# A change to a kernel

A Trainium2 kernel in raw Bass. Each change is traced through the code before it is run; then its result is given, and at the end why.

## The inputs

From the reference program:

~~~python
kernel_name = 'mk_flamingo_gated_d1_seqx_r4_2fd0ee'
~~~

The reference program's inputs, by name, type and shape:

~~~text
x: float32 [4, 1024, 256]
ctx_768: float32 [4, 77, 192]
g_xattn: float32 [1]
g_ffn: float32 [1]
L0_xattn_Wq: float32 [256, 1024]
L0_xattn_Wk: float32 [192, 1024]
L0_xattn_Wv: float32 [192, 1024]
L0_xattn_Wo: float32 [1024, 256]
L0_xattn_bo: float32 [256]
L0_ffn_ln_w: float32 [256]
L0_ffn_ln_b: float32 [256]
L0_ffn_Wqkv: float32 [1536, 256]
L0_ffn_Wout_l: float32 [256, 512]
L0_ffn_rt_q: float32 [1, 256]
L0_ffn_rt_kv: float32 [1, 256]
L0_ffn_gamma: float32 [256]
L0_ffn_Wq: float32 [512, 256]
L0_ffn_Wkv: float32 [1024, 256]
L0_ffn_Wout_h: float32 [256, 512]
L0_ffn_null_kv: float32 [2, 8, 64]
L0_ffn_null_q: float32 [256]
~~~

## The kernel

This version passes the check below. Parts that the changes do not touch are left out, as marked.

~~~python
from contextlib import ExitStack
from math import log
import concourse.bass as bass
from concourse import mybir
F32 = mybir.dt.float32
F32R = mybir.dt.float32r
F16 = mybir.dt.float16
I32 = mybir.dt.int32
U32 = mybir.dt.uint32
ACT = mybir.ActivationFunctionType
ALU = mybir.AluOpType
AX_X = mybir.AxisListType.X
P = 128
B, N, C = 4, 1024, 256
CC = C // P
TB = N // P
NT = B * TB
EPS = 1e-5
XH, XD, M, XC = 16, 64, 77, 192
# ... lines 20 to 23 left out
KT = -(-S1 // P)
S1P = KT * P
PW = 2 * M
# ... lines 27 to 31 left out
H, DH, W = 8, 64, 64
HP = H // 2
IN = H * DH
SCALE = DH ** -0.5
NQ, NKV = 128, 256
# ... lines 37 to 43 left out
SEG = N * R // P
NEG = -1e9
SMALLEST = 87.33655
def flat(ap):
    return ap.rearrange("p a b -> p (a b)")
def cols(ap, m):
    return ap.rearrange("p (h o) -> p h o", o=1).to_broadcast([ap.shape[0], ap.shape[1], m])
class Space:
    def __init__(self, nc, stack, phase):
        self.nc, self.stack, self.phase = nc, stack, phase
    def sb(self, name, shape, dt=F32):
        return self.stack.enter_context(self.nc.sbuf_tensor(f"{self.phase}_{name}", shape, dt))
    def sem(self, name):
        return self.stack.enter_context(self.nc.semaphore(f"{self.phase}_{name}"))
def cross_attention(nc, k, ps, d):
    XR, MV, RS, ident, tg, sraw = k["XR"], k["MV"], k["RS"], k["ident"], k["tg"], k["sraw"]
    with ExitStack() as stack:
# ... lines 61 to 69 left out
        probs = s.sb("probs", [P, 4, S1P])
# ... lines 71 to 73 left out
        mx, sm, rc = s.sb("mx", [P, 2, XH]), s.sb("sm", [P, 2, XH]), s.sb("rc", [P, 2, XH])
# ... lines 75 to 82 left out
        banks_s, banks_p, bank_h, bank_o = ps[0:3], ps[3:6], ps[6], ps[7]
# ... lines 84 to 87 left out
        pool_once, vec_once, act_once = s.sem("pool_once"), s.sem("vec_once"), s.sem("act_once")
# ... lines 89 to 92 left out
        scored, max_made, exp_made = s.sem("scored"), s.sem("max_made"), s.sem("exp_made")
        recip_made, probs_made = s.sem("recip_made"), s.sem("probs_made")
        p_turned, phi_made, plo_made = s.sem("p_turned"), s.sem("phi_made"), s.sem("plo_made")
        pv_done, bias_added, x1_made = s.sem("pv_done"), s.sem("bias_added"), s.sem("x1_made")
# ... lines 97 to 161 left out
        def _(act):
# ... lines 163 to 200 left out
            def batch_row(b, last):
# ... lines 202 to 207 left out
                for t in range(TB + 2):
# ... lines 209 to 213 left out
                    if t < TB:
                        for j, (c0, c1) in enumerate(SCOLS):
# ... lines 216 to 221 left out
                            for hd in range(c0 // M, c1 // M):
                                at = slice(M * hd, M * (hd + 1))
                                ins = act.activation(probs[:, t % 4, at], banks_s[j][:, M * hd - c0:M * (hd + 1) - c0], ACT.Exp,
                                                     bias=mx[:, t % 2, hd:hd + 1], accum_out=sm[:, t % 2, hd:hd + 1])
# ... lines 226 to 236 left out
        def _(dve):
# ... lines 238 to 251 left out
            def low_u(b, t):
                for n in u_fills(t):
                    bank, hi, lo = u_group(n)
                    dve.wait_ge(u_hi, UN * b + n + 1)
                    dve.tensor_tensor(lo, bank, hi.bitcast(F32), ALU.subtract).then_inc(u_lo, 1)
            def low_g(b, n):
                bank, hi, lo = g_group(n)
# ... lines 259 to 279 left out
            def batch_row(b, last):
                for t in range(TB + 2):
# ... lines 282 to 287 left out
                    for j, (c0, c1) in enumerate(SCOLS):
# ... lines 289 to 293 left out
                        if j == 0 and t >= 2:
                            for q in range(3):
                                w = min(512, S1P - 512 * q)
                                at = slice(512 * q, 512 * q + w)
# ... lines 298 to 335 left out
                rows = slice(b * TB, (b + 1) * TB) if last else bass.ds(b * TB, TB)
# ... lines 337 to 345 left out
        def _(pe):
# ... lines 347 to 359 left out
            def make_g(b, n):
                bank, _, _ = g_group(n)
# ... lines 362 to 378 left out
            def batch_row(b, last):
                for t in range(TB + 2):
# ... lines 381 to 405 left out
                    for n in u_fills(t):
# ... lines 407 to 410 left out
                        bank, _, _ = u_group(n)
                        for j in range(2):
                            q = 2 * n + j
                            over = [p for p in range(XP) if PW * p < P * (q + 1) and PW * (p + 1) > P * q]
                            for p in over:
                                at = P - 1 + P * q - PW * p
# ... lines 417 to 437 left out
def rsqrt_step(dve, out, r, a, tmp, sem, n):
    dve.tensor_tensor(tmp[:], r[:], r[:], ALU.mult).then_inc(sem, 1)
    dve.wait_ge(sem, n + 1)
    dve.tensor_tensor(tmp[:], tmp[:], a[:], ALU.mult).then_inc(sem, 1)
    dve.wait_ge(sem, n + 2)
    dve.tensor_scalar(tmp[:], tmp[:], -0.5, 1.5, ALU.mult, ALU.add).then_inc(sem, 1)
    dve.wait_ge(sem, n + 3)
    dve.tensor_tensor(out[:], r[:], tmp[:], ALU.mult).then_inc(sem, 1)
# ... lines 446 to 448 left out
def windowed_attention(nc, k, ps, d):
    XR, MV, ident, tg, sraw, IDX, X = k["XR"], k["MV"], k["ident"], k["tg"], k["sraw"], k["IDX"], k["X"]
    with ExitStack() as stack:
# ... lines 452 to 460 stand in the diff
        OT = s.sb("OT", [P, HP * P])
        outb = s.sb("outb", [P, 2, C])
        null = s.sb("null", [P, C])
# ... lines 464 to 472 stand in the diff
        SM = s.sb("SM", [P, R * TB, 2])
        blocks = s.sb("blocks", [P, 3, P])
        fold = s.sb("fold", [P, SEG])
        rows = s.sb("rows", [P, 4])
        bits = s.sb("bits", [P, 16, 4], I32)
        smax, T, base, one, lnc, need, part, own_max, prefix = (s.sb(n, [P, 1]) for n in (
            "smax", "T", "base", "one", "lnc", "need", "part", "own_max", "prefix"))
# ... lines 480 to 485 left out
        k1, kk, lift, log_lift = (rows[:, n:n + 1] for n in range(4))
        inv_k, same, prior = blocks[:, 0], blocks[:, 1], blocks[:, 2]
        total = ps[7][:, C:C + 4]
        counts, found_ps, ranks_ps = ps[4][:, 0:4], ps[4][:, 16:16 + 2 * R], ps[5][:, 0:R * TB]
        r_loaded, turned, renewed, r_exp, parted, summed, ln_made = (s.sem(n) for n in (
            "r_loaded", "r_turned", "r_renewed", "r_exp", "r_parted", "r_summed", "r_ln"))
# ... lines 492 to 529 stand in the diff
            return range(GH + t * GH // 2, GH + (t + 1) * GH // 2)
        @block.sync
        def _(sp):
            sp.dma_start(rows[:], d["rows128"]).then_inc(r_loaded, 16)
            sp.dma_start(bits[:], d["bits128"]).then_inc(r_loaded, 16)
            sp.dma_start(blocks[:], d["blocks"]).then_inc(r_loaded, 16)
            sp.dma_start(fold[:], d["fold"]).then_inc(r_loaded, 16)
# ... lines 537 to 543 stand in the diff
            zv = d["z_rows"].rearrange("(t p) c -> p t c", p=P)
            ov = d["out"].rearrange("(t p) c -> p t c", p=P)
            def store(i):
                for j in range(2):
                    sp.wait_ge(z_made, 2 * i + j + 1)
                    sp.dma_start(zv[:, bass.ds(2 * i + j, 1)], XR[:, bass.ds(2 * i + j, 1)]).then_inc(z_stored, 16)
# ... lines 550 to 553 left out
            sp.wait_ge(qkv_mult, NG * B)
# ... lines 555 to 560 left out
            sp.wait_ge(z_stored, 16 * NT)
# ... lines 562 to 564 left out
        def _(pool):
            pool.memset(SM[:], 0.0).then_inc(pool_once, 1)
            pool.memset(Z[:], 0.0).then_inc(pool_once, 1)
            pool.memset(one[:], 1.0).then_inc(pool_once, 1)
            pool.memset(part4[:], 0.0).then_inc(pool_once, 1)
            pool.iota(ranks[:], pattern=[[1, P]], base=1, channel_multiplier=0,
# ... lines 571 to 628 stand in the diff
                        pool.wait_ge(x_gathered, 32 * t)
                    v = t - 3
                    if v >= 0:
# ... lines 632 to 634 left out
                        pool.tensor_tensor(outb[:, v % 2], flat(XR[:, bass.ds(i, 1)]), null[:], ALU.add).then_inc(out_made, 1)
# ... lines 636 to 640 left out
        def _(act):
            act.wait_ge(once, 3)
# ... lines 643 to 647 left out
            act.activation(S[:], ps[2][:, 0:SEG], ACT.Copy).then_inc(split, 1)
            def log_sum():
                act.activation(lnc[:], total[:, 0:1], ACT.Ln, scale=lift).then_inc(ln_made, 1)
            def renew(n):
                act.wait_ge(renewed, 3 * n)
                act.activation(Wt[:], D[:], ACT.Exp).then_inc(r_exp, 1)
            def high(b, t):
                act.wait_ge(yT_made, 2 * (b * TB + t) + 2)
                act.activation(ysplit[:, t // HB, 0, :, P * (t % HB):P * (t % HB + 1)], yT[:, t % 2], ACT.Copy).then_inc(yhi_made, 1)
            act.wait_ge(once, 17)
            act.activation(Wt[:], D[:], ACT.Exp).then_inc(r_exp, 1)
            for t in range(HB):
                high(0, t)
# ... lines 661 to 667 stand in the diff
                    bank = group_bank(n)
                    half, kind, m = GROUPS[n]
                    at = slice(512 * half, 512 * half + 512)
                    if kind == "v":
                        act.activation(V[:, HB * half + m], bank[:], ACT.Copy).then_inc(qkv_evac, 1)
# ... lines 673 to 699 stand in the diff
                    ahead = t == TB + 1 and not last
                    if ahead:
                        for m in range(3):
                            high(b + 1, m)
                    if u >= 0:
                        act.wait_ge(pv_done, b * TB + u + 1)
                        act.activation(OT[:], bank_v[:], ACT.Copy).then_inc(oT_made, 1)
# ... lines 707 to 724 left out
        def _(dve):
            def normalise(b, t):
                i = b * TB + t
                dve.tensor_scalar(y[:, t % 2], flat(XR[:, bass.ds(i, 1)]), MV[:, bass.ds(i, 1), 0],
                                  R2[:, bass.ds(i, 1)], ALU.subtract, ALU.mult).then_inc(y_made, 1)
            def scale_shift(b, t):
# ... lines 731 to 733 left out
                for c in range(CC):
                    dve.tensor_scalar(yT[:, t % 2, c], y_bank(t)[:, P * c:P * (c + 1)], wb[:, 0, c:c + 1],
                                      wb[:, 1, c:c + 1], ALU.mult, ALU.add).then_inc(yT_made, 1)
            def low(b, t):
                dve.wait_ge(yhi_made, b * TB + t + 1)
                at = slice(P * (t % HB), P * (t % HB + 1))
                dve.tensor_tensor(ysplit[:, t // HB, 1, :, at], yT[:, t % 2], ysplit[:, t // HB, 0, :, at].bitcast(F32),
                                  ALU.subtract).then_inc(ylo_made, 1)
            dve.tensor_scalar(LA[:, 1], MV[:, :, 1], EPS, EPS, ALU.add, ALU.mult).then_inc(once, 1)
# ... lines 743 to 749 stand in the diff
            dve.wait_ge(pool_once, 6)
            for half in range(2):
                at = slice(SEG * half, SEG * (half + 1))
                dve.tensor_tensor(SM[at, :, half].rearrange("p (j i) -> p j i", j=2), sraw[at],
                                  RS[at].rearrange("p (o i) -> p o i", o=1).to_broadcast([SEG, 2, NT]),
                                  ALU.mult).then_inc(once, 1)
# ... lines 756 to 759 left out
            dve.tensor_reduce(own_max[:], S[:], AX_X, ALU.max).then_inc(once, 1)
            dve.wait_ge(turned, 2)
            dve.tensor_reduce(maxes[:, 0:R], ps[4][0:1, 0:P].rearrange("p (r q) -> p r q", r=R), AX_X, ALU.max).then_inc(once, 1)
# ... lines 763 to 768 left out
            dve.tensor_tensor(base[:], T[:], smax[:], ALU.min).then_inc(once, 1)
            dve.wait_ge(once, 16)
            dve.tensor_scalar(D[:], S[:], base[:], CAP, ALU.subtract, ALU.min).then_inc(once, 1)
            def first_sum(n):
                dve.wait_ge(r_exp, n + 1)
                dve.tensor_scalar(J[:], Wt[:], one[:], None, ALU.min, ALU.add, accum_out=part[:]).then_inc(parted, 1)
            def next_sum(n):
                dve.wait_ge(summed, n + 1)
                dve.tensor_scalar(J[:], Wt[:], total[:, 0:1], None, ALU.min, ALU.add, accum_out=part[:]).then_inc(parted, 1)
            def renew(n):
                dve.wait_ge(ln_made, n)
                dve.scalar_tensor_tensor(T[:], lnc[:], log_lift, base[:], ALU.subtract, ALU.add).then_inc(renewed, 1)
                dve.wait_ge(renewed, 3 * n - 2)
# ... lines 782 to 788 stand in the diff
                    normalise(0, t + 2)
                if t == 0:
# ... lines 791 to 793 left out
            low(0, HB - 1)
            renew(1)
            def keys():
                dve.tensor_scalar(J[:], S[:], T[:], 0.0, ALU.subtract, ALU.min).then_inc(bit_step, 1)
                dve.wait_ge(bit_step, 1)
                dve.tensor_scalar(V_key[:], J[:], -1.0, SMALLEST, ALU.mult, ALU.min).then_inc(bit_step, 1)
# ... lines 800 to 832 left out
            def name_tokens():
# ... lines 834 to 839 left out
                dve.tensor_tensor(late[:], late[:], tokens, ALU.mult).then_inc(picked, 1)
                dve.wait_ge(picked, 12)
                dve.tensor_tensor(tk[:, :, :, 0], tokens, late[:], ALU.subtract).then_inc(picked, 1)
                dve.tensor_scalar(tk[:, :, :, 1], late[:], 0.0, None, ALU.add).then_inc(picked, 1)
                dve.wait_ge(picked, 14)
                for r in range(R):
                    if r >= 2:
                        dve.wait_ge(found, r - 1)
                    dve.tensor_tensor(hot[:, r % 2], cols(posT[:, r], P), ranks[:].rearrange("p (o n) -> p o n", o=1).to_broadcast([P, TB, P]),
                                      ALU.is_equal).then_inc(hot_made, 1)
                dve.wait_ge(found, R)
                for b in range(B):
                    dve.tensor_scalar(IDX[:, 3 * b:3 * b + 1], found_ps[:, 2 * b:2 * b + 1], float(N * b), None, ALU.add)
# ... lines 853 to 858 stand in the diff
                if stage == "bisect":
                    keys()
                if stage == "name":
                    rank()
                for t in range(HB, TB):
# ... lines 864 to 871 left out
                for t in range(TB + 3):
# ... lines 873 to 876 left out
                        next_sum(update_slot(b, t, 1))
                    if stage == "bisect" and t < TB:
# ... lines 879 to 901 stand in the diff
                        dve.tensor_tensor(hA[:], hA[:], k["xmv"][:, :, 1], ALU.max).then_inc(scale_step, 1)
                    ahead = t == TB + 1 and not last
# ... lines 904 to 909 left out
                    if v >= 0:
                        i = b * TB + v
# ... lines 912 to 917 stand in the diff
                    if ahead:
                        scale_shift(b + 1, 2)
# ... lines 920 to 925 left out
                    if stage == "bisect" and t < TB:
                        keep(2 * t)
# ... lines 928 to 937 stand in the diff
                        else:
                            renew(b * 2 + (t // HB + 2))
# ... lines 940 to 959 left out
        def _(pe):
# ... lines 961 to 987 left out
            def batch_row(b, stage, last=False):
                def slot(t, n):
# ... lines 990 to 992 left out
                        update(update_slot(b, t, n))
# ... lines 994 to 1001 stand in the diff
                    half, kind, m = GROUPS[n]
                    for q, (a, w, c) in enumerate(passes):
                        if kind == "v":
                            lhs, rhs = ysplit[:, half, a, c, P * m:P * (m + 1)], w[:, c, 2 * IN:3 * IN]
                        else:
                            f = IN * (kind == "k") + P * m
                            lhs, rhs = w[:, c, f:f + P], ysplit[:, half, a, c]
                        ins = pe.matmul(group_bank(n)[:], lhs, rhs, start=(q == 0), stop=(q == len(passes) - 1))
                    ins.then_inc(qkv_mult, 1)
# ... lines 1011 to 1017 left out
                    if stage == "name" and n == 5:
                        pe.wait_ge(picked, 9)
                        for half in range(2):
                            ins = pe.matmul(ranks_ps[SEG * half:SEG * (half + 1)], D[:], ident[:, half::2], start=True, stop=True)
                        ins.then_inc(turned, 1)
                    if stage == "name" and n in NAMED:
                        for r in NAMED[n]:
                            pe.wait_ge(hot_made, r + 1)
# ... lines 1026 to 1070 stand in the diff
                    ahead = t == TB + 1 and not last
                    if ahead:
                        turn(b + 1, 0)
                        turn(b + 1, 1)
                    if v >= 0:
                        i = b * TB + v
                        pe.wait_ge(oT_made, i + 1)
                        if v >= 1:
                            pe.wait_ge(z_made, i)
                        if stage == "descend" and t in (HB, TB):
                            pe.wait_ge(ln_made, b * 2 + (t // HB + 1))
                        if stage == "bisect" and t == TB:
                            pe.wait_ge(bit_step, 3 * TB * 2 + 3)
                        for p in range(HP):
                            ins = pe.matmul(bank_o[:, 0:C], OT[:, P * p:P * (p + 1)], WoT[:, p], start=(p == 0), stop=(p == HP - 1))
                        ins.then_inc(projected, 1)
                    if ahead:
# ... lines 1088 to 1102 stand in the diff
                    if t < TB:
                        slot(t, 2)
# ... lines 1105 to 1108 left out
def chosen_attention(nc, k, ps, d):
    ident, tg, IDX, X, mv, scl = k["ident"], k["tg"], k["IDX"], k["X"], k["xmv"], k["scl"]
    Wq, Wkv, Wo = k["hWq"], k["hWkv"], k["hWo"]
    with ExitStack() as stack:
        s = Space(nc, stack, "chosen")
        s.sb("weights", [P, 3 * CC * IN + HP * C])
        Z, out_rows = s.sb("Z", [P, B, C]), s.sb("out_rows", [P, B, C])
        gam = s.sb("gam", [P, CC])
        xn, xT = s.sb("xn", [P, 3, C]), s.sb("xT", [P, CC, 3 * P])
        QT, KD, V = s.sb("QT", [P, HP, P]), s.sb("KD", [P, HP, 2, NKV]), s.sb("V", [P, 2, IN])
        NK, nk, NV = s.sb("NK", [P, HP * H]), s.sb("nk", [P, HP]), s.sb("NV", [H, IN])
        E, e0 = s.sb("E", [P, H, NKV]), s.sb("e0", [P, H])
        mx, sm, rc = s.sb("mx", [P, H]), s.sb("sm", [P, H]), s.sb("rc", [P, H])
        pT, p0T, OT = s.sb("pT", [P, H, 2, P]), s.sb("p0T", [H, P]), s.sb("OT", [P, HP * P])
        null_ps, p0_ps = ps[7][:, 0:H], ps[7][0:H, P:2 * P]
        bank_v, bank_o = ps[0], ps[1]
# ... lines 1125 to 1128 left out
        loaded, null_loaded, z_gathered, scattered = (s.sem(n) for n in (
            "h_loaded", "null_loaded", "z_gathered", "scattered"))
        pool_once = s.sem("pool_once")
# ... lines 1132 to 1134 left out
        scored, max_made, shifted, exp_made = s.sem("scored"), s.sem("max_made"), s.sem("shifted"), s.sem("exp_made")
        sum_made, probs_made = s.sem("sum_made"), s.sem("probs_made")
        p_turned, pT_made, pv_done, oT_made = s.sem("p_turned"), s.sem("pT_made"), s.sem("pv_done"), s.sem("oT_made")
# ... lines 1138 to 1140 left out
        def _(sp):
# ... lines 1142 to 1147 left out
        def _(pool):
            def rows_of(g):
                return bass.IndirectOffsetOnAxis(ap=IDX[:, g:g + 1].bitcast(U32), axis=0)
            def normalise(b):
                at = slice(3 * b, 3 * b + 3)
# ... lines 1153 to 1172 left out
        def _(act):
            act.wait_ge(pool_once, 3)
            def queries_keys(n):
                act.wait_ge(q_mult, n + 1)
                act.activation(QT[:].rearrange("p k n -> p (k n)"), ps[6][:], ACT.Copy, scale=SCALE).then_inc(q_made, 1)
                for m in range(HP):
                    if m % 2 == 0:
                        act.wait_ge(k_mult, 2 * n + m // 2 + 1)
                    for j in range(2):
                        rows = slice(DH * j, DH * (j + 1))
                        act.activation(KD[rows, m, j], ps[4 + m // 2][rows, NKV * (m % 2):NKV * (m % 2 + 1)],
                                       ACT.Copy).then_inc(kd_made, 1)
            def batch_row(b, last):
                for half in range(2):
                    if half == 0:
                        act.wait_ge(max_made, 5 * b + 5)
                    for h in range(4 * half, 4 * half + 4):
                        ins = act.activation(E[:, h], ps[h // 2][:, NKV * (h % 2):NKV * (h % 2 + 1)], ACT.Exp,
                                             bias=mx[:, h:h + 1], accum_out=sm[:, h:h + 1])
# ... lines 1192 to 1207 left out
        def _(dve):
# ... lines 1209 to 1224 left out
            def batch_row(b, last):
                if not last:
                    scale_turned(b + 1)
                for p in range(HP):
                    dve.wait_ge(scored, 4 * b + p + 1)
                    dve.tensor_reduce(mx[:, 2 * p:2 * p + 2], ps[p][:].rearrange("p (h m) -> p h m", m=NKV), AX_X, ALU.max,
                                      negate=True).then_inc(max_made, 1)
# ... lines 1232 to 1235 left out
                for half in range(2):
                    at = slice(4 * half, 4 * half + 4)
# ... lines 1238 to 1252 left out
                rows = slice(b, b + 1) if last else bass.ds(b, 1)
# ... lines 1254 to 1261 left out
        def _(pe):
# ... lines 1263 to 1287 left out
            def batch_row(b, last):
# ... lines 1289 to 1301 left out
                for g in range(4):
# ... lines 1303 to 1312 left out
                    for q in range(4):
                        hh, kc = 2 * g + q // 2, q % 2
# ... lines 1315 to 1319 left out
                for p in range(HP):
                    for kc in range(3):
                        for j in range(2):
                            hh = 2 * p + j
# ... lines 1324 to 1340 left out
            pe.wait_ge(null_loaded, 16 * H)
# ... lines 1342 to 1345 left out
def build_program(nc, d):
    with ExitStack() as stack:
        s = Space(nc, stack, "all")
# ... lines 1349 to 1355 stand in the diff
            k["Wst"] = Space(nc, early, "window").sb("Wst", [P, CC, 3 * IN])
        cross_attention(nc, k, ps, d)
        k["X"], k["xmv"], k["scl"] = s.sb("X", [P, G, C]), s.sb("xmv", [P, G, 2]), s.sb("scl", [P, G])
        with ExitStack() as early:
            w = Space(nc, early, "chosen")
            k["hWq"], k["hWkv"], k["hWo"] = w.sb("Wq", [P, CC, IN]), w.sb("Wkv", [P, CC, 2 * IN]), w.sb("Wo", [P, HP, C])
        windowed_attention(nc, k, ps, d)
        chosen_attention(nc, k, ps, d)
def kernel(x, ctx_768, g_xattn, g_ffn, L0_xattn_Wq, L0_xattn_Wk, L0_xattn_Wv, L0_xattn_Wo, L0_xattn_bo,
# ... lines 1365 to 1377 left out
    arrays = {
# ... lines 1379 to 1387 left out
        "hWkvT": lay(np.reshape(L0_ffn_Wkv, (H, 2, DH, C)).transpose(3, 1, 0, 2).reshape(C, 2 * IN)),
        "hWoutT": lay(np.transpose(L0_ffn_Wout_h)),
        "null_k": lay(np.reshape(L0_ffn_null_kv[0], (HP, P)).T), "null_v": lay(L0_ffn_null_kv[1]), "null_q": lay(L0_ffn_null_q),
        "rows128": np.array([[log(N) - log(q * FETCH), q, 2.0 ** lift(q), lift(q) * log(2.0)] for q in ks for _ in range(P // R)], np.float32),
        "bits128": np.array([[[0, 1 << 30, 1 << 30, 1 << 30]] + [[j << i for j in range(4)] for i in range(28, -1, -2)]] * P, np.int32),
# ... lines 1393 to 1399 stand in the diff
    d["out"] = nc.dram_tensor("out", (B * N, C), F32, kind="ExternalOutput").ap()
    build_program(nc, d)
    r = run_bass_kernel_spmd(nc, [arrays], core_ids=[0])
    return r.results[0]["out"].reshape(B, N, C)
~~~

## The check

Each version is built for the chip and then run in the instruction-level simulator with its race detector on. The run must end, and the outputs must be finite and agree with the reference within bounds. A version can fail by a data race, a semaphore race, a deadlock, NaN or inf, wrong values, a read of memory that it has not written, or a refusal by the build. The simulator fills memory that was never written with NaN and refuses most reads of bytes that still belong to an earlier tile. The race detector takes semaphore waits and drains, with what follows from them, as order. Queue order serves between TensorE's matmuls and transposes, except in the row-tile case below; on another engine it does not order a compute instruction's write after an earlier compute instruction's read, whatever the distance. It also counts as data races, when nothing orders them, two engines on one PSUM bank and 32-partition quadrant, reads included; two matmuls from different row tiles of one tiling mode into one bank and quadrant; and two Pool instructions in which different Q7 cores both read or both write the same 16 partitions, the cores being counted from each operand's start partition. A wait on an engine's compute instruction covers its earlier compute instructions. Most reads of SBUF or PSUM bytes last written under another tensor's name are refused, padding included.

## Change 1, to the kernel above

~~~diff
--- before.py
+++ after.py
@@ -452,9 +452,9 @@
         s = Space(nc, stack, "window")
         Whi, Wlo = s.sb("Whi", [P, CC, 3 * IN], F32R), s.sb("Wlo", [P, CC, 3 * IN], F32R)
         QT = s.sb("QT", [P, HP, N])
-        KD = s.sb("KD", [P, HP, 2, N])
+        KT = s.sb("KT", [P, HP, N])
         V = s.sb("V", [P, TB, IN])
-        VX = s.sb("VX", [P, TB, IN])
+        VS = s.sb("VS", [P, TB, HP, DH])
         WoT = s.sb("WoT", [P, HP, C])
         y = s.sb("y", [P, 2, C])
         yT = s.sb("yT", [P, 2, CC, P])
@@ -464,9 +464,8 @@
         RR, LA, LB, LC = (s.sb(n, [P, 2, NT]) for n in ("RR", "wLA", "wLB", "wLC"))
         RS, R2 = RR[:, 0], RR[:, 1]
         wb = s.sb("wb", [P, 2, CC])
-        edge = s.sb("edge", [P, 2])
+        ones, masked = s.sb("ones", [P, W]), s.sb("masked", [P, W])
         mx, sm, rc = s.sb("wmx", [P, 2, H]), s.sb("wsm", [P, 2, H]), s.sb("wrc", [P, 2, H])
-        mxe = s.sb("wmxe", [P, H])
         bst = s.sb("wbst", [P, 2, 6])
         hA, hB, hC = (s.sb(n, [P, G]) for n in ("hA", "hB", "hC"))
         S, D, Wt, J, V_key, LT, EQ, Z = (s.sb(f"r{n}", [P, SEG]) for n in ("S", "D", "Wt", "J", "V", "LT", "EQ", "Z"))
@@ -492,38 +491,34 @@
         bit_step, compared, counted, picked, hot_made, found, idx_made, x_gathered = (s.sem(n) for n in (
             "r_bit", "r_compared", "r_counted", "r_picked", "r_hot", "r_found", "r_idx", "x_gathered"))
         Wst = k["Wst"]
-        with ExitStack() as early:
-            ysplit = Space(nc, early, "window").sb("ysplit", [P, 2, 2, CC, 4 * P], F32R)
-        probs = s.sb("wprobs", [P, 2, H, 2 * P])
-        E = s.sb("E", [P, 2, H, 3 * W])
-        with ExitStack() as early:
-            hot = Space(nc, early, "window").sb("hot", [P, 2, TB, P], F16)
-        pT = s.sb("wpT", [P, H, 2, P])
-        banks_s, bank_e, banks_p, bank_v, bank_o = ps[0:2], ps[2], ps[3:6], ps[6], ps[7]
+        ysplit = s.sb("ysplit", [P, 2, 2, CC, 4 * P], F32R)
+        E = s.sb("E", [P, 3, H, 3 * W])
+        hot = s.sb("hot", [P, 2, TB, P], F16)
+        pT, pTe = s.sb("wpT", [P, H, P]), s.sb("wpTe", [P, HP, P])
+        bank_v, bank_o = ps[6], ps[7]
         loaded, w_loaded, once, split = s.sem("w_loaded2"), s.sem("w_loaded3"), s.sem("w_once"), s.sem("w_split")
-        pool_once, z_stored, cleared = s.sem("w_pool"), s.sem("z_stored"), s.sem("w_cleared")
+        pool_once, z_stored = s.sem("w_pool"), s.sem("z_stored")
         hw_loaded, x_stats, wlo_made = s.sem("hw_loaded"), s.sem("x_stats"), s.sem("wlo_made")
         scale_step, lns = s.sem("w_scale_step"), s.sem("w_lns")
         out_stored = [s.sem("out_stored_0"), s.sem("out_stored_1")]
         y_made, y_turned, yT_made, yhi_made, ylo_made = (s.sem(n) for n in (
             "y_made", "y_turned", "yT_made", "yhi_made", "ylo_made"))
-        qkv_mult, qkv_evac, vx_made = s.sem("qkv_mult"), s.sem("qkv_evac"), s.sem("vx_made")
-        scored, max_made, max_joined, shifted, exp_made = (s.sem(n) for n in (
-            "w_scored", "w_max", "w_max_joined", "w_shifted", "w_exp"))
-        sum_made, recip_made, probs_made = s.sem("w_sum"), s.sem("w_recip"), s.sem("w_probs")
-        p_turned, pT_made, pv_done, oT_made = s.sem("w_p_turned"), s.sem("w_pT"), s.sem("w_pv"), s.sem("w_oT")
+        qkv_mult, qkv_evac, vs_made = s.sem("qkv_mult"), s.sem("qkv_evac"), s.sem("vs_made")
+        scored, max_made, exp_made = s.sem("w_scored"), s.sem("w_max"), s.sem("w_exp")
+        recip_made, probs_made = s.sem("w_recip"), s.sem("w_probs")
+        p_turned, pT_made, pTe_made = s.sem("w_p_turned"), s.sem("w_pT"), s.sem("w_pTe")
+        pv_done, oT_made = s.sem("w_pv"), s.sem("w_oT")
         projected, z_made, out_made = s.sem("w_projected"), s.sem("z_made"), s.sem("out_made")
         HB = TB // 2
         GROUPS = [(half, kind, m) for half in range(2) for kind in "qkv" for m in range(4)]
         NG, GH = len(GROUPS), len(GROUPS) // 2
-        NEV = NG + 2 * HP
         NAMED = {GH - 3: (0,), GH - 2: (1, 2), GH - 1: (3, 4), GH: (5, 6, 7)}
-        NVX = 2 * TB - 2
         block = stack.enter_context(nc.Block())
-        def evacs(n):
-            return sum(2 if kind == "k" else 1 for _, kind, _ in GROUPS[:n + 1])
         def group_bank(n):
-            return ps[n % 4] if n < GH else ps[3 + n % 4]
+            return ps[n % 4] if n < GH else ps[(6, 4, 5)[n % 3]]
+        def head_bank(h):
+            g, i, j = h // 4, h // 2 % 2, h % 2
+            return ps[g + 2 * j][:, 3 * W * i:3 * W * (i + 1)]
         def y_bank(t):
             return ps[t % 2] if t < HB else ps[6 + t % 2]
         def fills(t):
@@ -537,7 +532,6 @@
             sp.dma_start(null[:], d["null_q"].rearrange("(o n) -> o n", o=1).to_broadcast([P, C])).then_inc(loaded, 16)
             sp.dma_start(wb[:, 0], d["ln_w"]).then_inc(loaded, 16)
             sp.dma_start(wb[:, 1], d["ln_b"]).then_inc(loaded, 16)
-            sp.dma_start(edge[:], d["edge"]).then_inc(loaded, 16)
             sp.dma_start(WoT[:], d["WoutlT"].rearrange("(k p) n -> p k n", p=P)).then_inc(w_loaded, 16)
             for j in range(2):
                 sp.dma_start(outb[:, j], d["x"][0:P, :]).then_inc(out_stored[j], 16)
@@ -571,58 +565,26 @@
                       allow_small_or_imprecise_dtypes=True).then_inc(pool_once, 1)
             pool.iota(token[:], pattern=[[P, TB]], base=0, channel_multiplier=1,
                       allow_small_or_imprecise_dtypes=True).then_inc(pool_once, 1)
-            pool.memset(KD[:], 0.0).then_inc(pool_once, 1)
+            pool.memset(ones[:], 1.0).then_inc(pool_once, 1)
             pool.wait_ge(split, 3)
             pool.tensor_tensor(flat(Wlo[:]), flat(Wst[:]), flat(Whi[:]).bitcast(F32), ALU.subtract).then_inc(wlo_made, 1)
-            pool.memset(VX[:], 0.0).then_inc(pool_once, 1)
             pool.wait_ge(wlo_made, 1)
-            pool.wait_ge(loaded, 16 * 4)
+            pool.wait_ge(loaded, 16 * 3)
             pool.tensor_tensor(null[:], null[:], tg[:, 1:2].to_broadcast([P, C]), ALU.mult).then_inc(pool_once, 1)
-            pool.wait_ge(pool_once, 9)
+            pool.wait_ge(pool_once, 8)
             def gather(g):
                 if g == 0:
                     pool.wait_ge(idx_made, 1)
                 pool.indirect_dma_start(X[:, g], None, d["x1_rows"],
                                         bass.IndirectOffsetOnAxis(ap=IDX[:, g:g + 1].bitcast(U32), axis=0)).then_inc(x_gathered, 16)
-            def spread_values(b, half):
-                for m in range(HB):
-                    t = HB * half + m
-                    n = NVX * b + max(2 * t - 1, 0)
-                    pool.wait_ge(qkv_evac, NEV * b + evacs(GROUPS.index((half, "v", m))))
-                    if t >= 1:
-                        pool.wait_ge(vx_made, n)
-                        pool.tensor_tensor(VX[0:W, t - 1], V[0:W, t], Z[0:W, 0:1].to_broadcast([W, IN]), ALU.add).then_inc(vx_made, 1)
-                        n = n + 1
-                    if t < TB - 1:
-                        if t >= 1:
-                            pool.wait_ge(vx_made, n)
-                        pool.tensor_tensor(VX[W:P, t + 1], V[W:P, t], Z[W:P, 0:1].to_broadcast([W, IN]), ALU.add).then_inc(vx_made, 1)
-            def clear(b, half):
-                pool.wait_ge(vx_made, NVX * b + (2 * HB - 1 if half == 0 else NVX))
-                pool.wait_ge(qkv_mult, NG * b + GH * (half + 1))
-                zero = Z[:].rearrange("p (o n) -> p o n", o=1).to_broadcast([P, H, W])
-                pool.tensor_tensor(probs[0:W, half, :, P:P + W], zero[0:W], zero[0:W], ALU.mult).then_inc(cleared, 1)
-                pool.wait_ge(cleared, 4 * b + 2 * half + 1)
-                pool.tensor_tensor(probs[W:P, half, :, P + W:2 * P], zero[W:P], zero[W:P], ALU.mult).then_inc(cleared, 1)
-                pool.wait_ge(cleared, 4 * b + 2 * half + 2)
             def tiles(b, gathers):
                 for t in range(TB + 3):
-                    if t < 2:
-                        spread_values(b, t)
-                        clear(b, t)
                     if t < TB:
                         i = b * TB + t
-                        pool.wait_ge(recip_made, i + 1)
-                        if t >= 2:
-                            pool.wait_ge(p_turned, 4 * (i - 1))
-                        r = rc[:, t % 2]
-                        pool.tensor_tensor(probs[:, t % 2, :, 0:P], E[:, t % 2, :, 0:P], cols(r, P), ALU.mult).then_inc(probs_made, 1)
-                        pool.wait_ge(probs_made, 3 * i + 1)
-                        pool.tensor_tensor(probs[0:W, t % 2, :, P + W:2 * P], E[0:W, t % 2, :, P:3 * W],
-                                           cols(rc[0:W, t % 2], W), ALU.mult).then_inc(probs_made, 1)
-                        pool.tensor_tensor(probs[W:P, t % 2, :, P:P + W], E[W:P, t % 2, :, P:3 * W],
-                                           cols(rc[W:P, t % 2], W), ALU.mult).then_inc(probs_made, 1)
-                        pool.wait_ge(probs_made, 3 * i + 3)
+                        for g in range(2):
+                            pool.wait_ge(recip_made, 2 * i + g + 1)
+                            e = E[:, t % 3, 4 * g:4 * g + 4]
+                            pool.tensor_tensor(e, e, cols(rc[:, t % 2, 4 * g:4 * g + 4], 3 * W), ALU.mult).then_inc(probs_made, 1)
                     if gathers and 0 < t <= 3 * B // 2:
                         for g in (2 * t - 2, 2 * t - 1):
                             gather(g)
@@ -661,7 +623,6 @@
             act.wait_ge(summed, 1)
             log_sum()
             renew(1)
-            act.wait_ge(pool_once, 7)
             def batch_row(b, stage, last=False):
                 def out_of(n):
                     act.wait_ge(qkv_mult, NG * b + n + 1)
@@ -673,27 +634,34 @@
                     elif kind == "q":
                         act.activation(QT[:, m, at], bank[:], ACT.Copy, scale=SCALE).then_inc(qkv_evac, 1)
                     else:
-                        for j in range(2):
-                            rows = slice(DH * j, DH * (j + 1))
-                            act.activation(KD[rows, m, j, at], bank[rows, :], ACT.Copy).then_inc(qkv_evac, 1)
+                        act.activation(KT[:, m, at], bank[:], ACT.Copy).then_inc(qkv_evac, 1)
+                def weigh(t, g):
+                    i = b * TB + t
+                    act.wait_ge(max_made, 2 * i + g + 1)
+                    if g == 0 and t >= 3:
+                        act.wait_ge(p_turned, 3 * (i - 2))
+                    for h in range(4 * g, 4 * g + 4):
+                        ins = act.activation(E[:, t % 3, h], head_bank(h), ACT.Exp, bias=mx[:, t % 2, h:h + 1],
+                                             accum_out=sm[:, t % 2, h:h + 1])
+                    ins.then_inc(exp_made, 1)
                 for n in range(GH):
                     out_of(n)
                     if n >= 2 and n % 2 == 0 and n <= 8:
                         high(b, HB + n // 2 - 1)
                 for t in range(TB + 2):
                     u = t - 2
+                    if t < TB:
+                        weigh(t, 0)
                     if t < 2:
                         for n in fills(t)[0:HP]:
                             out_of(n)
                     if u >= 0:
-                        for g in range(4):
-                            n = 4 * u + g
-                            act.wait_ge(p_turned, 4 * TB * b + n + 1)
-                            act.activation(pT[:, 2 * g:2 * g + 2].rearrange("p h k n -> p (h k n)"), banks_p[n % 3][:],
+                        for g in range(2):
+                            act.wait_ge(p_turned, 3 * (b * TB + u) + g + 1)
+                            act.activation(pT[:, 4 * g:4 * g + 4].rearrange("p h n -> p (h n)"), ps[4 + g],
                                            ACT.Copy).then_inc(pT_made, 1)
                     if t < TB:
-                        act.wait_ge(shifted, b * TB + t + 1)
-                        act.activation(E[:, t % 2], E[:, t % 2], ACT.Exp).then_inc(exp_made, 1)
+                        weigh(t, 1)
                     if t < 2:
                         for n in fills(t)[HP:]:
                             out_of(n)
@@ -743,7 +711,7 @@
             dve.tensor_scalar(LA[:, 0], MV[:, :, 1], EPS, None, ALU.add).then_inc(once, 1)
             dve.wait_ge(once, 2)
             dve.tensor_tensor(LA[:, 1], LA[:, 1], MV[:, :, 1], ALU.add).then_inc(once, 1)
-            dve.memset(mxe[:], 0.0).then_inc(once, 1)
+            dve.memset(masked[:], NEG / W).then_inc(once, 1)
             dve.wait_ge(split, 2)
             dve.wait_ge(once, 4)
             rsqrt_step(dve, RR, LC, LA, LB, once, 4)
@@ -782,7 +750,7 @@
                 dve.tensor_tensor(base[:], T[:], smax[:], ALU.min).then_inc(renewed, 1)
                 dve.wait_ge(renewed, 3 * n - 1)
                 dve.tensor_scalar(D[:], S[:], base[:], CAP, ALU.subtract, ALU.min).then_inc(renewed, 1)
-            dve.wait_ge(loaded, 16 * 4)
+            dve.wait_ge(loaded, 16 * 3)
             for t in range(HB):
                 scale_shift(0, t)
                 if t + 2 < HB:
@@ -853,6 +821,13 @@
                     ins = dve.tensor_scalar(IDX[:, 3 * b + 1:3 * b + 3], found_ps[:, 2 * (B + b):2 * (B + b) + 2],
                                             float(N * b), None, ALU.add)
                 ins.then_inc(idx_made, 1)
+            def swap_values(b, half):
+                for m in range(HB):
+                    t = HB * half + m
+                    dve.wait_ge(qkv_evac, NG * b + GROUPS.index((half, "v", m)) + 1)
+                    for j in range(2):
+                        to, of = slice(W * j, W * (j + 1)), slice(W * (1 - j), W * (2 - j))
+                        dve.tensor_copy(VS[to, t], V[of, t].rearrange("p (x j n) -> p x j n", j=2, n=DH)[:, :, j]).then_inc(vs_made, 1)
             def batch_row(b, stage, last=False):
                 normalise(b, HB)
                 normalise(b, HB + 1)
@@ -879,23 +854,15 @@
                         compare(2 * t)
                     if t < TB:
                         i = b * TB + t
-                        dve.wait_ge(scored, i + 1)
-                        own = mx[:, t % 2]
-                        for j in range(2):
-                            dve.tensor_reduce(own[:, 4 * j:4 * j + 4], banks_s[j][:].rearrange("p (h m) -> p h m", m=P),
-                                              AX_X, ALU.max).then_inc(max_made, 1)
-                        dve.tensor_reduce(mxe[:], bank_e[:].rearrange("p (h m) -> p h m", m=W), AX_X, ALU.max).then_inc(max_made, 1)
-                        dve.wait_ge(max_made, 3 * i + 3)
-                        mask = edge[:, 0:1] if t == 0 else edge[:, 1:2] if t == TB - 1 else 0.0
-                        dve.scalar_tensor_tensor(own, mxe[:], mask, own, ALU.add, ALU.max).then_inc(max_joined, 1)
-                        dve.wait_ge(max_joined, i + 1)
-                        if t >= 2:
-                            dve.wait_ge(probs_made, 3 * (i - 1))
-                        for j in range(2):
-                            dve.tensor_tensor(E[:, t % 2, 4 * j:4 * j + 4, 0:P], banks_s[j][:].rearrange("p (h m) -> p h m", m=P),
-                                              cols(mx[:, t % 2, 4 * j:4 * j + 4], P), ALU.subtract)
-                        dve.scalar_tensor_tensor(E[:, t % 2, :, P:3 * W], bank_e[:].rearrange("p (h m) -> p h m", m=W), mask,
-                                                 cols(own, W), ALU.add, ALU.subtract).then_inc(shifted, 1)
+                        for g in range(2):
+                            dve.wait_ge(scored, 2 * i + g + 1)
+                            dve.tensor_reduce(mx[:, t % 2].rearrange("p (g i j) -> p g j i", i=2, j=2)[:, g],
+                                              k["psum"][:, g:g + 3:2, 0:6 * W].rearrange("p j (i m) -> p j i m", m=3 * W),
+                                              AX_X, ALU.max, negate=True).then_inc(max_made, 1)
+                    if t == 0:
+                        swap_values(b, 0)
+                    if t == 2:
+                        swap_values(b, 1)
                     if t == TB + 1 and last:
                         dve.tensor_scalar(hA[:], k["xmv"][:, :, 1], EPS, TINY, ALU.add, ALU.mult).then_inc(scale_step, 1)
                         dve.wait_ge(scale_step, 1)
@@ -912,6 +879,10 @@
                         xt = flat(XR[:, bass.ds(i, 1)])
                         dve.wait_ge(projected, i + 1)
                         dve.scalar_tensor_tensor(xt, bank_o[:, 0:C], tg[:, 1:2], xt, ALU.mult, ALU.add).then_inc(z_made, 1)
+                    if 0 <= t - 2 < TB:
+                        u = b * TB + t - 2
+                        dve.wait_ge(p_turned, 3 * (u + 1))
+                        dve.tensor_copy(flat(pTe[:]), ps[4]).then_inc(pTe_made, 1)
                     if t == TB and not last:
                         normalise(b + 1, 0)
                         normalise(b + 1, 1)
@@ -928,10 +899,12 @@
                         compare(2 * t + 1)
                     if t < TB:
                         i = b * TB + t
-                        dve.wait_ge(exp_made, i + 1)
-                        dve.tensor_reduce(sm[:, t % 2], E[:, t % 2], AX_X, ALU.add).then_inc(sum_made, 1)
-                        dve.wait_ge(sum_made, i + 1)
-                        dve.reciprocal(rc[:, t % 2], sm[:, t % 2]).then_inc(recip_made, 1)
+                        if t >= 2:
+                            dve.wait_ge(probs_made, 2 * (i - 1))
+                        for g in range(2):
+                            dve.wait_ge(exp_made, 2 * i + g + 1)
+                            at = slice(4 * g, 4 * g + 4)
+                            dve.reciprocal(rc[:, t % 2, at], sm[:, t % 2, at]).then_inc(recip_made, 1)
                     if stage == "descend" and t < TB:
                         if t % HB < HB - 1:
                             next_sum(update_slot(b, t, 3))
@@ -994,8 +967,10 @@
                     if stage == "bisect" and n >= 1:
                         count(2 * t + n - 1)
                 def project(n):
-                    if n >= 4:
-                        pe.wait_ge(qkv_evac, NEV * b + evacs(max(n - 4, GH - 1) if n >= GH else n - 4))
+                    if 4 <= n < GH:
+                        pe.wait_ge(qkv_evac, NG * b + n - 3)
+                    if n >= GH + 3:
+                        pe.wait_ge(qkv_evac, NG * b + n - 2)
                     if stage == "name" and n == GH + 1:
                         pe.wait_ge(idx_made, 1)
                     passes = [(a, w, c) for a, w in ((0, Whi), (0, Wlo), (1, Whi)) for c in range(CC)]
@@ -1026,45 +1001,51 @@
                             for t in range(TB):
                                 ins = pe.matmul(found_ps[:, 2 * r:2 * r + 2], hot[:, r % 2, t], tk[:, r, t], start=(t == 0), stop=(t == TB - 1))
                             ins.then_inc(found, 1)
+                def score(t, g):
+                    if t >= 1:
+                        pe.wait_ge(exp_made, 2 * (b * TB + t) - 1 + g)
+                    both = [(2 * g + i, i, j, slice(DH * j, DH * (j + 1))) for i in range(2) for j in range(2)]
+                    for p, i, j, rows in both:
+                        pe.matmul(ps[g + 2 * j][:, 3 * W * i:3 * W * i + P], QT[rows, p, P * t:P * (t + 1)],
+                                  KT[rows, p, P * t:P * (t + 1)], start=True, stop=True)
+                    for w, near in enumerate((2 * t - 1, 2 * t + 2)):
+                        for p, i, j, rows in both:
+                            out = ps[g + 2 * j][W * w:W * (w + 1), 3 * W * i + P:3 * W * (i + 1)]
+                            if 0 <= near < 2 * TB:
+                                ins = pe.matmul(out, QT[rows, p, P * t + W * w:P * t + W * (w + 1)],
+                                                KT[rows, p, W * near:W * (near + 1)], start=True, stop=True)
+                            else:
+                                ins = pe.matmul(out, ones[rows], masked[rows], start=True, stop=True)
+                    ins.then_inc(scored, 1)
                 pe.wait_ge(ylo_made, b * TB + HB)
                 for n in range(GH):
                     project(n)
                     if n % 2 == 1 and n < 8:
                         turn(b, HB + n // 2)
                 pe.wait_ge(ylo_made, b * TB + TB)
-                pe.wait_ge(qkv_evac, NEV * b + evacs(GH - 1))
+                pe.wait_ge(qkv_evac, NG * b + GH)
                 for t in range(TB + 3):
                     u, v = t - 2, t - 3
                     if t < TB:
-                        if t >= 1:
-                            pe.wait_ge(shifted, b * TB + t)
-                        for p in range(HP):
-                            pe.matmul(banks_s[p // 2][:, 2 * P * (p % 2):2 * P * (p % 2 + 1)], QT[:, p, P * t:P * (t + 1)],
-                                      KD[:, p, :, P * t:P * (t + 1)], start=True, stop=True)
+                        score(t, 0)
                         slot(t, 0)
-                        before, after = max(2 * t - 1, 0), min(2 * t + 2, 2 * TB - 1)
-                        for p in range(HP):
-                            for j, w in enumerate((before, after)):
-                                ins = pe.matmul(bank_e[W * j:W * (j + 1), 2 * W * p:2 * W * (p + 1)],
-                                                QT[:, p, P * t + W * j:P * t + W * (j + 1)],
-                                                KD[:, p, :, W * w:W * (w + 1)], start=True, stop=True)
-                        ins.then_inc(scored, 1)
+                        score(t, 1)
                     if t < 2:
                         for n in fills(t):
                             project(n)
                     if 0 <= u < TB:
                         i = b * TB + u
                         if u == 0:
-                            pe.wait_ge(qkv_evac, NEV * (b + 1))
-                        pe.wait_ge(probs_made, 3 * (i + 1))
-                        for g in range(4):
-                            n = 4 * u + g
-                            if n >= 3:
-                                pe.wait_ge(pT_made, 4 * TB * b + n - 2)
+                            pe.wait_ge(qkv_evac, NG * (b + 1))
+                        for g in range(2):
+                            pe.wait_ge(probs_made, 2 * i + g + 1)
+                            if u >= 1:
+                                if g == 0:
+                                    pe.wait_ge(pTe_made, i)
+                                else:
+                                    pe.wait_ge(pT_made, 2 * i)
                             for q in range(4):
-                                hh, kc = 2 * g + q // 2, q % 2
-                                ins = pe.transpose(banks_p[n % 3][:, P * q:P * (q + 1)],
-                                                   probs[:, u % 2, hh, P * kc:P * (kc + 1)], ident[:])
+                                ins = pe.transpose(ps[4 + g][:, P * q:P * (q + 1)], E[:, u % 3, 4 * g + q, 0:P], ident[:])
                             ins.then_inc(p_turned, 1)
                     if t < TB:
                         slot(t, 1)
@@ -1088,15 +1069,28 @@
                         turn(b + 1, 2)
                     if 0 <= u < TB:
                         i = b * TB + u
-                        pe.wait_ge(pT_made, 4 * (i + 1))
-                        pe.wait_ge(vx_made, NVX * b + min(2 * u + 2, NVX))
+                        pe.wait_ge(pT_made, 2 * i + 1)
                         for p in range(HP):
-                            for kc, val in enumerate((V, VX)):
-                                for j in range(2):
-                                    hh = 2 * p + j
-                                    ins = pe.matmul(bank_v[DH * j:DH * (j + 1), P * p:P * (p + 1)],
-                                                    val[:, u, DH * hh:DH * (hh + 1)], pT[:, hh, kc],
-                                                    start=(kc == 0), stop=(kc == 1))
+                            ins = pe.transpose(ps[4][:, P * p:P * (p + 1)], E[:, u % 3, 2 * p:2 * p + 2, P:3 * W], ident[:])
+                        ins.then_inc(p_turned, 1)
+                        pe.wait_ge(pT_made, 2 * (i + 1))
+                        for p in range(HP):
+                            for j in range(2):
+                                hh = 2 * p + j
+                                pe.matmul(bank_v[DH * j:DH * (j + 1), P * p:P * (p + 1)], V[:, u, DH * hh:DH * (hh + 1)], pT[:, hh],
+                                          start=(p == 0), stop=False, skip_group_check=True)
+                        pe.wait_ge(pTe_made, i + 1)
+                        if u in (0, HB - 1):
+                            pe.wait_ge(vs_made, 2 * TB * b + (TB if u == 0 else 2 * TB))
+                        for p in range(HP):
+                            for w, near in enumerate((u - 1, u + 1)):
+                                if 0 <= near < TB:
+                                    for j in range(2):
+                                        rows, hh = slice(W * j, W * (j + 1)), 2 * p + j
+                                        val = V[rows, near, DH * hh:DH * (hh + 1)] if w != j else VS[rows, near, p]
+                                        ins = pe.matmul(bank_v[rows, P * p + W * w:P * p + W * (w + 1)], val,
+                                                        pTe[rows, p, W * w:W * (w + 1)],
+                                                        start=False, stop=True, skip_group_check=True)
                         ins.then_inc(pv_done, 1)
                     if ahead:
                         turn(b + 1, 3)
@@ -1349,7 +1343,8 @@
         k = {"XR": s.sb("XR", [P, NT, C]), "ident": s.sb("ident", [P, P]), "MV": s.sb("MV", [P, NT, 2]),
              "RS": s.sb("RS", [P, NT]), "tg": s.sb("tg", [P, 2]), "sraw": s.sb("sraw", [P, 2, NT]),
              "IDX": s.sb("IDX", [P, 3 * B], I32)}
-        ps = [stack.enter_context(nc.psum_tensor(f"ps{i}", [P, 512], F32)) for i in range(8)]
+        k["psum"] = stack.enter_context(nc.psum_tensor("psum", [P, 8, 512], F32))
+        ps = [k["psum"][:, i] for i in range(8)]
         for name in ("x1_rows", "z_rows"):
             d[name] = nc.dram_tensor(name, (B * N, C), F32, kind="Internal").ap()
         with ExitStack() as early:
@@ -1393,7 +1388,6 @@
         "blocks": np.stack([same / (np.repeat(ks, P // R)[None, :] * FETCH), same,
                             same * (np.arange(P)[:, None] < np.arange(P)[None, :])], 1).astype(np.float32),
         "fold": np.array([[float(p % SEG == i) for i in range(SEG)] for p in range(P)], np.float32),
-        "edge": np.array([[NEG * (p < W), NEG * (p >= W)] for p in range(P)], np.float32),
     }
     nc = bacc.Bacc("TRN2", target_bir_lowering=False, num_devices=1)
     d = {n: nc.dram_tensor(n, a.shape, mybir.dt.from_np(a.dtype), kind="ExternalInput").ap() for n, a in arrays.items()}
~~~

### Trace

1. Hunks in order.
- Tensors: `KD` becomes `KT`, `VX` becomes `VS`; `edge` and `mxe` go; `ones` and `masked` arrive. `E` gets 3 slots; `ysplit` and `hot` stop sharing space; `probs` goes; `pTe` arrives.
- Banks: scores in 0-3, turned weights in 4 and 5, `bank_v` 6, `bank_o` 7. `group_bank` for n>=12 is (6,4,5)[n%3].
- Semaphores: `cleared`, `vx_made`, `max_joined`, `shifted`, `w_sum` go; `vs_made` and `pTe_made` arrive.
- SP: the `edge` load goes.
- Pool: `ones` memset, in-place scaling of `E`, `pool_once` 8, `loaded` 3.
- ACT: one K evacuation, `weigh`, two `pT` copies.
- DVE: `masked`, `swap_values`, negated max, `pTe` copy, reciprocal per half.
- PE: waits in `project`, `score`, turns, value matmuls.
- Build: one PSUM tensor [P,8,512].

2. Space. Old: KD 32, VX 16, probs over ysplit 16, E 12, pT over hot 8, total 84 KiB. New: KT 16, VS 8, ysplit 16, E 18, hot 4, pT 4, pTe 2, ones and masked 0.5, total 68.5 KiB. It shrinks. PSUM is 8 x 2 KiB, exactly full.

3. Set-up counts. `loaded`: null and two `wb` loads, 3 x 16, matches. `pool_once`: six printed earlier instructions, `ones` 7, null 8, matches 8. `masked` takes the `once` increment of `mxe`, so later counts hold. Does PE wait for `ones`? It precedes `wlo_made` on Pool, and PE reads `Wlo` before any score; the PE wait for `Wlo` is left out. `masked` precedes `ylo_made` on DVE, on which PE waits.

4. Score layout. Head h=4g+2i+j goes to `ps[g+2*j]`, columns 192i. Row tile j writes only banks g+2j, so the two row tiles never share a bank. Own keys fill columns 0-127 and edge keys 128-191 of each 192, halves w=0,1. At t=0, w=0, near=-1: ones times masked gives 64 x (-1e9/64) = -1e9. At t=7, w=1, near=16: the same. Largest column is 384, inside one bank.

5. Max. `k["psum"][:, g:g+3:2, 0:6*W]` is banks g and g+2, viewed as [P,j,i,192]. The output view "p (g i j) -> p g j i" gives [P,2,2] in matching order. `negate=True` makes it the bias -max. All columns were written. The read spans two banks but only one PSUM input, which VectorE may take.

6. Bank order for scores. `score(t,g)` waits `exp_made` 2i-1+g: t=1, g=0 needs 1, g=1 needs 2. DVE's max precedes exp through `max_made`. ACT on banks 0,2 beside DVE on 1,3 is disjoint. For b>=1, t=0: earlier transposes waited `probs_made` of tile 7, and `qkv_evac, NG*b+GH` covers groups 8-11. `turn(b+1,0)` into bank 0 comes after the own-key turns of tile 7, so it is covered too.

7. Projections. n=4 waits 1 (group 0), n=11 waits 8 (group 7). n=12,13,14 use banks 6,4,5; n=15 waits 13, so group 12 left bank 6; n=23 waits 21. Bank 6 held y transposes, covered by `ylo_made, b*TB+TB`. Bank 4 holds `found_ps` in stage name; n=13 is the first there and waits `idx_made`. Evacuations are now one each: 24 per batch.

8. `E` and statistics. `weigh(3,0)` waits `p_turned` 3: tile 0's three turns, so slot 0 is free. t=7 waits 15, tile 4. For b>=1, t<3, ACT has waited `qkv_mult` of the new batch, issued after the old turns. `sm` reuse: `max_made` of tile t follows the reciprocals of t-2. `rc` at t=2 waits `probs_made` 2, tile 0. `mx` reuse follows through `scored` and `exp_made`. Pool reads and writes the same elements in place, all partitions from 0, so each core keeps its own.

9. Turned weights. PE g=0, u=1 waits `pTe_made` 1; g=1 waits `pT_made` 2. The edge turn waits `pT_made` 2i+1, so ACT has left bank 4. DVE copies it after `p_turned` 3(i+1). `pT` and `pTe` overwrites come after turns issued behind the previous value matmuls. The transpose input [P,2,64] has 128 free elements; as a three-dimensional operand it seems legal, though the Trainium skill does not state a builder rule for it.

10. Value product. Keys for w=0 are rows 64-127 of tile u-1; with j=1 they lie on V's rows, with j=0 in `VS[0:64]`, copied from `V[64:128]` even heads. For w=1 the mirror holds. Row tile j writes partitions 64j to 64j+63, distinct quadrants. Does `start=(p == 0)` lose sums? The Trainium skill's PSUM page says first_mm clears the bits over the bank and the written quadrants. Each j starts once; p=1..3 then overwrite on clear bits, and edges add. No later start cuts in.

11. `vs_made`: half 0 gives 8, and u=0 waits 8; half 1 gives 16, and u=3, which needs tile 4, waits 16. u=2 needs only tile 3. KT of tile 4 is first read at t=3, after `NG*(b+1)` was waited at t=2. Next-batch writes of V and VS sit behind `qkv_mult`.

12. Do `counts` in `ps[4]` collide with the edge turn that follows `slot(t,1)`? The body of `count` is left out. The printed `bit_step` wait before `bank_o` guards `ps[7]`, where `total` is four wide, which points to bank 7. In bank 7, `slot(t,1)` precedes project and DVE reads after `z_made`, as the order needs; that order is kept.

13. Deadlock, t=2: PE scores, projects none, turns u=0 on `probs_made`, then edge turn, needing ACT's g=0 copy, which follows `weigh(2,0)`. DVE runs max(2), `swap_values(b,1)` (needs ACT's t=1 evacuations, already supplied by PE), then `pTe`. ACT's `oT` needs `pv_done`, after `pTe`. `weigh(2,1)` comes before it. At t=9 the chain is project, edge turn, pTe, pv, oT. No cycle. In stage name, t=0 scores need no exp, so n=12 reaches `found` 8.

14. Removed waits: ACT's `pool_once, 7` served KD's zeros; `cleared` and `vx_made` served removed tensors. AP-valued `ps[i]` is only indexed or passed whole.

15. The riskiest access is the edge transpose into bank 4, closed by `pe.wait_ge(pT_made, 2 * i + 1)` and `pe.wait_ge(pTe_made, i)`. What remains uncertain is the unseen `count` bank and the three-dimensional transpose operand. A pass is expected.

Verdict before the run: it passes the check (chance of passing: 77 in 100).

### Result

The version was refused by the build.

~~~text
AssertionError: matmul: the stationary operand (lhsT) lowers to [[4608, 128], [192, 2], [1, 64]], which must be a [K, M] pattern with exactly one free dimension (got 3 dims including the partition dim); slice or rearrange lhsT so its free dims merge (the compiler back end: "RHS AP can only have one free dimension")
  line 1357, in build_program: windowed_attention(nc, k, ps, d)
  line 932, in windowed_attention: @block.tensor
  line 1100, in _: batch_row(b, "descend")
  line 1074, in batch_row: ins = pe.transpose(ps[4][:, P * p:P * (p + 1)], E[:, u % 3, 2 * p:2 * p + 2, P:3 * W], ident[:])
~~~

## Trying a fix

The build refuses the edge transpose in `batch_row`. The message's pattern is the stationary operand `E[:, u % 3, 2 * p:2 * p + 2, P:3 * W]`: `[4608, 128]` is 128 partitions of 3 x 8 x 192 elements, `[192, 2]` two heads, `[1, 64]` the edge keys. The heads lie 192 apart but each contributes only 64 elements, so the two free dimensions cannot merge. Step 9 took this for legal and step 15 left it open. The change set it off by packing a head pair into one turn. A repair must give each head its own one-dimensional operand, with head 2p+j landing on partitions 64j to 64j+63, where `pTe[rows, p]` expects it. Splitting the turn keeps `E` and its readers. The other printed stationary operands have one free dimension.

~~~diff
--- before.py
+++ after.py
@@ -1072,5 +1072,7 @@
                         pe.wait_ge(pT_made, 2 * i + 1)
                         for p in range(HP):
-                            ins = pe.transpose(ps[4][:, P * p:P * (p + 1)], E[:, u % 3, 2 * p:2 * p + 2, P:3 * W], ident[:])
+                            for j in range(2):
+                                ins = pe.matmul(ps[4][DH * j:DH * (j + 1), P * p:P * (p + 1)], E[:, u % 3, 2 * p + j, P:3 * W],
+                                                ident[:], start=True, stop=True)
                         ins.then_inc(p_turned, 1)
                         pe.wait_ge(pT_made, 2 * (i + 1))
~~~

Each operand is now [128, 64] with unit step, and a product with `ident` turns it exactly. The output halves at partitions 0 and 64 have the geometry of the old value matmuls, which passed. All eight instructions use all 128 rows, so no row tiles meet in bank 4, and the single increment on the last keeps `p_turned` at three per tile. The remaining risk is a later refusal or race that this assertion hid, chiefly in the row-tiled scores or the left-out `count`. Chance of passing: 74 in 100.

The patched version passed the check.

The run confirms that one free run per operand satisfies the build, and the whole version passes the simulator check; it was not run on a chip. The patch cures the fault, keeping every wait and giving up the turn of two heads at once: four transposes become eight matmuls. "A repair must give each head its own one-dimensional operand" is too strong: a pair stored as one run would also merge.

## Why change 1 failed

The rule comes from the build: without DoubleRow, as here, the free dimensions of lhsT must merge into one, so the outer step must equal the inner count times its step. Here the heads step by 192 and a run is 64. Before the change each turn read `probs[:, u % 2, hh, P * kc:P * (kc + 1)]`, a single run of 128 columns within one head, so nothing had to merge.

On a chip. The build refuses this version, so no program exists and nothing reaches a chip.

The trace in hindsight. Step 9 met the exact operand and let it go: "as a three-dimensional operand it seems legal". It counted 128 free elements but never wrote out the steps, though the printed shape of `E` and the slice `P:3 * W` give them. Step 15 kept the operand as an open doubt, yet named bank 4 as the riskiest access and forecast a pass.

Step 12 named `counts`, which is printed as `ps[4][:, 0:4]`, and then set that line aside: it inferred bank 7 for `count`, whose body is left out. The patched version passed with the race detector on, so no collision in bank 4 was reported; the run does not show which bank `count` writes.

To carry over. When a change feeds a matmul without DoubleRow, or a transpose, a stationary slice with more than one free dimension of count above 1, write out its [step, count] list: these free dimensions must merge into one, which needs each outer step to equal the count times the step of the dimension inside it.
